# A change to a kernel

A Trainium2 kernel in raw Bass. Each change is traced through the code before it is run; then its result is given, and at the end why.

## The inputs

From the reference program:

~~~python
kernel_name = 'mk_macaron_d1_jaxref_r8_d968ab'
_drawn_inputs = setup_inputs
def setup_inputs(seed: int=0):
    np.random.seed(seed)
    _w = jnp.asarray
    def _L0_attn_setup():
        import jax, jax.numpy as jnp
        import numpy as np
        D_MODEL = 128
        N_HEADS = 4
        N_KV_HEADS = 2
        HEAD_DIM = D_MODEL // N_HEADS
        N_REP = N_HEADS // N_KV_HEADS
        EPS_RMS = 1e-06
        EPS_NORM = 1e-12
        def _rmsnorm(x, w):
            var = jnp.mean(jnp.square(x), axis=-1, keepdims=True)
            return x * jax.lax.rsqrt(var + EPS_RMS) * w
        def _l2norm(x):
            n = jnp.sqrt(jnp.sum(jnp.square(x), axis=-1, keepdims=True))
            return x / jnp.maximum(n, EPS_NORM)
        key = jax.random.key(seed)
        ks = jax.random.split(key, 8)
        B, L = (2, 512)
        s = 0.02
        return {'x': jax.random.normal(ks[0], (B, L, D_MODEL), dtype=jnp.float32), 'norm_w': jnp.ones((D_MODEL,), dtype=jnp.float32), 'Wq': jax.random.normal(ks[1], (D_MODEL, N_HEADS * HEAD_DIM), dtype=jnp.float32) * s, 'Wk': jax.random.normal(ks[2], (D_MODEL, N_KV_HEADS * HEAD_DIM), dtype=jnp.float32) * s, 'Wv': jax.random.normal(ks[3], (D_MODEL, N_KV_HEADS * HEAD_DIM), dtype=jnp.float32) * s, 'Wo': jax.random.normal(ks[4], (N_HEADS * HEAD_DIM, D_MODEL), dtype=jnp.float32) * s, 'gate': jnp.asarray(0.1, dtype=jnp.float32), 'log_temperature': jnp.asarray(np.log(10.0), dtype=jnp.float32)}
    _L0_attn_in = _L0_attn_setup()
    def _L0_ffn_setup():
        import jax, jax.numpy as jnp
        import numpy as np
        DIM = 128
        HIDDEN = 384
        SCALE = 1.0 / 127.0
        def _dequant(w_int, dtype):
            return w_int.astype(dtype) * jnp.asarray(SCALE, dtype)
        key = jax.random.key(seed)
        k_x, k_g, k_u, k_d = jax.random.split(key, 4)
        x = jax.random.normal(k_x, (4, 256, DIM), dtype=jnp.float32)
        w_gate = jax.random.randint(k_g, (HIDDEN, DIM), -127, 128, dtype=jnp.int32)
        w_up = jax.random.randint(k_u, (HIDDEN, DIM), -127, 128, dtype=jnp.int32)
        w_down = jax.random.randint(k_d, (DIM, HIDDEN), -127, 128, dtype=jnp.int32)
        return {'x': x, 'w_gate': w_gate, 'w_up': w_up, 'w_down': w_down}
    _L0_ffn_in = _L0_ffn_setup()
    _d = {'L0_attn_x': _L0_attn_in['x'], 'L0_attn_norm_w': _L0_attn_in['norm_w'], 'L0_attn_Wq': _L0_attn_in['Wq'], 'L0_attn_Wk': _L0_attn_in['Wk'], 'L0_attn_Wv': _L0_attn_in['Wv'], 'L0_attn_Wo': _L0_attn_in['Wo'], 'L0_attn_gate': _L0_attn_in['gate'], 'L0_attn_log_temperature': _L0_attn_in['log_temperature'], 'L0_ffn_w_gate': _L0_ffn_in['w_gate'], 'L0_ffn_w_up': _L0_ffn_in['w_up'], 'L0_ffn_w_down': _L0_ffn_in['w_down']}
    _x0 = _d['L0_attn_x']
    _d['L0_attn_x'] = jax.random.normal(jax.random.fold_in(jax.random.key(seed), 1), (8, 1024, 128), dtype=_x0.dtype)
    del _x0
    return _d
def setup_inputs(seed=0):
    import zlib
    import numpy as np
    out = dict(_drawn_inputs(seed))
    spreads = {'L0_attn_norm_w': (1.0, 0.6)}
    factors = {'L0_attn_Wq': 64.0, 'L0_attn_Wk': 64.0, 'L0_attn_Wv': 64.0, 'L0_attn_Wo': 64.0}
    for name, (base, spread) in spreads.items():
        noise = np.random.default_rng([zlib.crc32(name.encode()), seed]).standard_normal(out[name].shape)
        drawn = base * np.exp(spread * noise) if base else spread * noise
        out[name] = jnp.asarray(drawn.astype(out[name].dtype))
    for name, factor in factors.items():
        out[name] = (out[name] * factor).astype(out[name].dtype)
    return out
~~~

## The kernel

This version passes the check below. Parts that the changes do not touch are left out, as marked.

~~~python
import concourse.bass as bass
from concourse import mybir
from contextlib import ExitStack
dt = mybir.dt
ALU = mybir.AluOpType
ACT = mybir.ActivationFunctionType
AXX = mybir.AxisListType.X
def macaron_kernel(nc, x, norm_w, wq, wk, wv, wo, gate, log_temp, w_gate, w_up, w_down, out):
    f32, f16, bf16, i32 = dt.float32, dt.float16, dt.bfloat16, dt.int32
    P = 128
    B, L, D = x.shape
    HID = w_gate.shape[0]
    NJ = HID // P
    DQ, DK = wq.shape[1], wk.shape[1]
    HD = 32
    NH, NKV = DQ // HD, DK // HD
    NQK = NH + NKV
    TPC = 4
    CH = TPC * P
    NT = B * L // P
    NC = NT // TPC
    TPB = L // P
    QCS = L // CH
    LN_EPS, RMS_EPS, L2_MIN = 1e-5, 1e-6, 1e-12
    QSCALE = 64.0
    MASKED = -3e38
# ... lines 27 to 29 left out
    with ctx:
        def sb(name, shape, d=f32):
            return ctx.enter_context(nc.sbuf_tensor(name, shape, d))
        def sem(name):
            return ctx.enter_context(nc.semaphore(name))
        X = sb("X", [P, NT, D])
# ... lines 36 to 41 left out
        one = sb("one", [P, TPC])
# ... lines 43 to 46 left out
        WT = sb("WT", [P, 2, 3 * NJ, P], f16)
        qkvo = sb("qkvo", [P, DQ + 2 * DK + D])
        QKVO = sb("QKVO", [P, 2, DQ + 2 * DK + D], f16)
        NQKV = DQ + 2 * DK
# ... lines 51 to 67 left out
        MV = [sb(f"MV{i}", [P, TPC, 2]) for i in range(2)]
        RS = [sb(f"RS{i}", [P, TPC]) for i in range(2)]
        XN = [sb(f"XN{i}", [P, TPC, P]) for i in range(2)]
        XS = [sb(f"XS{i}", [P, 2, TPC, P], f16) for i in range(2)]
        XT = [sb(f"XT{i}", [P, 2, CH], f16) for i in range(2)]
        SG = [sb(f"SG{i}", [P, CH]) for i in range(NJ)]
        H = [sb(f"H{i}", [P, CH]) for i in range(NJ)]
        HH = [sb(f"HH{i}", [P, NJ, CH], f16) for i in range(2)]
        HL = [sb(f"HL{i}", [P, NJ, CH], f16) for i in range(2)]
        rv = sb("rv", [P, TPC])
        RMS = sb("RMS", [P, TPC])
        A1 = sb("A1", [P, TPC])
        B1 = sb("B1", [P, TPC])
        SQ = sb("SQ", [P, TPC, NQK * HD])
        SS = [sb(f"SS{i}", [P, TPC, NQK]) for i in range(2)]
        R = [sb(f"R{i}", [P, TPC, NQK]) for i in range(2)]
        QN = sb("QN", [P, TPC, NQK, HD])
        ST = sb("ST", [P, TPC, NQK, 4, HD], f16)
        QT = [sb(f"QT{i}", [P, NH, L], f16) for i in range(2)]
        KT = [sb(f"KT{i}", [P, NKV, L], f16) for i in range(2)]
        V = [sb(f"V{i}", [P, TPB, NQKV]) for i in range(2)]
        PT = [sb(f"PT{i}", [P, NH, CH]) for i in range(2)]
        PVS = sb("PVS", [P, 2, CH])
        RD = sb("RD", [P, CH])
        bridge = sb("bridge", [P, 1])
        ON = sb("ON", [P, CH])
        OH = sb("OH", [P, CH], f16)
        OL = sb("OL", [P, CH], f16)
        bank = [ctx.enter_context(nc.psum_tensor(f"bank{i}", [P, 2, CH], f32)) for i in range(4)]
        GU = bank[0:2]
        XP = bank[2][:, 0, :].bitcast(f16).rearrange("p (s n) -> p s n", s=2)
        DN = [bank[3][:, i, :].rearrange("p (t d) -> p t d", t=TPC) for i in range(2)]
        SP_ = bank[0:2]
        PVD = bank[2][:, :, :]
        MB = [bank[3][:, i, :] for i in range(2)]
        s_xl = [sem(f"s_xl{i}") for i in range(2)]
        s_xin = [sem(f"s_xin{i}") for i in range(2)]
        (s_w, s_wo_in, s_one, s_wready, s_wprep, s_wt, s_wpe, s_kact, s_const) = [sem("s_" + n) for n in (
            "w", "wo_in", "one", "wready", "wprep", "wt", "wpe", "kact", "const")]
        (s_stat, s_rstd, s_xn, s_xh, s_xp, s_xt, s_gu, s_silu, s_h, s_hh, s_hl, s_dn,
         s_res, s_out) = [sem("s_" + n) for n in (
            "stat", "rstd", "xn", "xh", "xp", "xt", "gu", "silu", "h", "hh", "hl", "dn",
            "res", "out")]
        (a_stat, a_rstd, a_coef, a_xn, a_y, a_xh, a_xl, a_sq, a_ss, a_r, a_qn, a_hi, a_h2, a_lo, a_full,
         a_free, a_cp, a_s, a_exp, a_pv, a_pvc, a_rd, a_on, a_oh, a_ol) = [sem("a_" + n) for n in (
            "stat", "rstd", "coef", "xn", "y", "xh", "xl", "sq", "ss", "r", "qn", "hi", "h2", "lo",
            "full", "free", "cp", "s", "exp", "pv", "pvc", "rd", "on", "oh", "ol")]
        block = ctx.enter_context(nc.Block())
        def drive(eng, step, n, head, tail):
            for i in range(head):
                step(i, i)
            with eng.Fori(0, (n - head - tail) // 2) as it:
                for u in range(2):
                    step(head + u, it * 2 + (head + u))
            for i in range(n - tail, n):
                step(i, i)
        def tiles(c):
            return X[:, bass.ds(c * TPC, TPC), :] if not isinstance(c, int) else \
                X[:, c * TPC:(c + 1) * TPC, :]
        def tile(c, t):
            if isinstance(c, int):
                return X[:, c * TPC + t, :]
            return X[:, bass.ds(c * TPC + t, 1), :].rearrange("p t d -> p (t d)")
        def ffn_x_lo(e, k, c, ph):
            e.wait_ge(s_xh, c + NC * ph + 1)
            e.tensor_tensor(XS[k % 2][:, 1, :, :], XN[k % 2][:, :, :], XS[k % 2][:, 0, :, :],
                            ALU.subtract).then_inc(s_xl[k % 2], 2)
        def ffn_dve(e, ph):
            def stats(k, c):
                if ph == 0:
                    e.wait_ge(s_xin[k % 2], (c - k % 2) * 8 + 16)
                g = c + NC * ph
                if k >= 1 or ph:
                    e.wait_ge(s_stat, 2 * g)
                for t in range(TPC):
                    i = e.bn_stats(bns[:, t, :], tile(c, t))
                i.then_inc(s_stat, 1)
            def aggregate(k, c):
                for t in range(TPC):
                    i = e.bn_aggr(MV[k % 2][:, t, :], bns[:, t, :])
                i.then_inc(s_stat, 1)
            def normalise(k, c):
                g = c + NC * ph
                e.wait_ge(s_rstd, 2 * g + 2)
                if k >= 2 or ph:
                    e.wait_ge(s_xl[k % 2], g - k % 2)
                for t in range(TPC):
                    i = e.tensor_scalar(XN[k % 2][:, t, :], tile(c, t), MV[k % 2][:, t, 0:1],
                                        RS[k % 2][:, t:t + 1], ALU.subtract, ALU.mult)
                i.then_inc(s_xn, 1)
            def hidden(k, c, j):
                n = (c + NC * ph) * NJ + j
                q = (k * NJ + j) % 2
                e.wait_ge(s_silu, n + 1)
                if k >= 1 or ph:
                    e.wait_ge(s_hh, n - NJ + 1)
                    e.wait_ge(s_hl, n - NJ + 1)
                e.scalar_tensor_tensor(H[j][:, :], SG[j][:, :], k_isilu[:, 0:1], GU[q][:, 1, :],
                                       ALU.mult, ALU.mult).then_inc(s_h, 1)
            def residual(k, c):
                e.wait_ge(s_dn, c + NC * ph + 1)
                e.scalar_tensor_tensor(tiles(c), DN[k % 2], k_ffn[:, 0:1], tiles(c),
                                       ALU.mult, ALU.add).then_inc(s_res, 1)
            def step(k, c):
                if k + 3 < NC:
                    e.wait_ge(s_stat, 2 * (c + 3 + NC * ph) + 1)
                if k + 2 < NC:
                    normalise(k + 2, c + 2)
                if k + 3 < NC:
                    aggregate(k + 3, c + 3)
                hidden(k, c, 0)
                hidden(k, c, 1)
                if k + 2 < NC and k % 2:
                    ffn_x_lo(e, k + 2, c + 2, ph)
                if k >= 2:
                    residual(k - 2, c - 2)
                hidden(k, c, 2)
                if k + 4 < NC:
                    stats(k + 4, c + 4)
# ... lines 187 to 198 left out
        def ffn_pool(e, ph):
            def rstd(k, c):
                g = c + NC * ph
                e.wait_ge(s_stat, 2 * g + 2)
                if k >= 2 or ph:
                    e.wait_ge(s_xn, g - 1)
                e.tensor_tensor(RS[k % 2][:, :], MV[k % 2][:, :, 1], eps_ln[:, :], ALU.add)\
                    .then_inc(s_rstd, 1)
                e.wait_ge(s_rstd, 2 * g + 1)
                e.tensor_tensor(RS[k % 2][:, :], RS[k % 2][:, :], nhalf[:, 0:TPC], ALU.pow)\
                    .then_inc(s_rstd, 1)
            def h_lo(k, c, j):
                n = (c + NC * ph) * NJ + j
                e.wait_ge(s_hh, n + 1)
                e.tensor_tensor(HL[k % 2][:, j, :], H[j][:, :], HH[k % 2][:, j, :],
                                ALU.subtract).then_inc(s_hl, 1)
            def step(k, c):
                if k >= 1:
                    h_lo(k - 1, c - 1, 1)
                    h_lo(k - 1, c - 1, 2)
                if k + 2 < NC and not k % 2:
                    ffn_x_lo(e, k + 2, c + 2, ph)
                if k + 3 < NC:
                    rstd(k + 3, c + 3)
                h_lo(k, c, 0)
# ... lines 224 to 230 left out
        def ffn_act(e, ph):
            def x_hi(k, c):
                g = c + NC * ph
                e.wait_ge(s_xn, g + 1)
                if k >= 2 or ph:
                    e.wait_ge(s_xp, g - 1)
                e.activation(XS[k % 2][:, 0, :, :], XN[k % 2][:, :, :], ACT.Copy).then_inc(s_xh, 1)
            def xt_out(k, c):
                e.wait_ge(s_xp, c + NC * ph + 1)
                e.activation(XT[k % 2][:, :, :], XP, ACT.Copy).then_inc(s_xt, 1)
            def silu(k, c, j):
                n = (c + NC * ph) * NJ + j
                q = (k * NJ + j) % 2
                e.wait_ge(s_gu, n + 1)
                if k >= 1 or ph:
                    e.wait_ge(s_h, n - NJ + 1)
                e.activation(SG[j][:, :], GU[q][:, 0, :], ACT.Silu, scale=k_silu[:, 0:1])\
                    .then_inc(s_silu, 1)
            def h_hi(k, c, j):
                n = (c + NC * ph) * NJ + j
                e.wait_ge(s_h, n + 1)
                if j == 0 and (k >= 2 or ph):
                    e.wait_ge(s_dn, c + NC * ph - 1)
                e.activation(HH[k % 2][:, j, :], H[j][:, :], ACT.Copy)\
                    .then_inc(s_hh, 1)
            def step(k, c):
                if k >= 1:
                    h_hi(k - 1, c - 1, 2)
                silu(k, c, 0)
                if k + 2 < NC:
                    x_hi(k + 2, c + 2)
                silu(k, c, 1)
                h_hi(k, c, 0)
                silu(k, c, 2)
                if k + 1 < NC:
                    xt_out(k + 1, c + 1)
                h_hi(k, c, 1)
# ... lines 268 to 272 left out
        def ffn_pe(e, ph, low):
            def x_t(k, c):
                g = c + NC * ph
                e.wait_ge(s_xl[k % 2], g - k % 2 + 2)
                if k >= 1 or ph:
                    e.wait_ge(s_xt, g)
                for part in range(2):
                    for t in range(TPC):
                        i = e.transpose(XP[:, part, t * P:(t + 1) * P], XS[k % 2][:, part, t, :],
                                        ident16[:, :])
                i.then_inc(s_xp, 1)
# ... lines 284 to 296 left out
            def down(k, c):
# ... lines 298 to 309 left out
                i.then_inc(s_dn, 1)
            def step(k, c):
                for j in range(NJ):
                    gate_up(k, c, j)
                    if j == 1 and k + 1 < NC:
                        x_t(k + 1, c + 1)
                if k >= 1:
                    down(k - 1, c - 1)
            x_t(0, 0)
            drive(e, step, NC, 4, 4)
            down(NC - 1, NC - 1)
        groups = [(qc, i) for qc in range(QCS) for i in range(TPC * (qc + 1))]
        NG = len(groups)
        G0 = TPC
        USES = {2: [("x", 0)], 3: [("qkv", 0, 0), ("qkv", 0, 1), ("x", 1)],
                4: [("qkv", 1, 0), ("qkv", 1, 1)], 5: [("wo", 1)],
                7: [("t", 0, 0), ("t", 0, 1)], 8: [("t", 0, 2), ("wo", 0)],
                10: [("t", 1, 0), ("t", 1, 1)], 11: [("t", 1, 2)]}
        FIRST = [("x", 0), ("qkv", 0, 0), ("qkv", 0, 1), ("x", 1), ("qkv", 1, 0), ("qkv", 1, 1)] + \
                [("t", h, j) for h in range(2) for j in range(3)]
        def uses_in(k, g):
            return [u for u in USES.get(g, [])
                    if not (u[0] != "wo" and k == B - 1) and not (u == ("wo", 1) and k == 0)]
        seq = [(None, u) for u in FIRST] + [(k, u) for k in range(B) for g in range(NG)
                                            for u in uses_in(k, g)] + [(B, ("wo", 1))]
        reads = {a_cp: 0, a_free: 0}
        USE = {}
        for n, (k, u) in enumerate(seq):
            s = a_cp if u[0] == "qkv" else a_free
            reads[s] += 1
            USE[k, u] = (n, s, reads[s])
        PER = {a_cp: 4, a_free: 10, a_full: 14}
        def at_batch(s, k, b, v):
            return v if k is None or isinstance(b, int) else v + (b - k) * PER[s]
        def await_full(e, k, b, u):
            n = USE[k, u][0]
            e.wait_ge(a_full, at_batch(a_full, k, b, n + 1))
            return MB[n % 2]
        def await_read(e, k, b, u):
            n, s, v = USE[k, u]
            e.wait_ge(s, at_batch(s, k, b, v))
        def width(g):
            qc, i = groups[g]
            return CH - max(0, i - TPC * qc) * P
        def att_pe(e):
            def scores(k, b, g, hp):
# ... lines 356 to 358 left out
                G = b * NG + g
                if k * NG + g >= 1:
                    e.wait_ge(a_exp, 2 * G + hp - 1)
                if hp == 0 and i == 0:
                    u = ("t", qc, 2)
                    await_read(e, *((k - 1, b - 1) if k else (None, None)), u)
                diag = i >= TPC * qc
                for h in range(2):
# ... lines 367 to 374 left out
            def weigh(k, b, g):
                qc, i = groups[g]
                n = width(g)
                G = b * NG + g
                e.wait_ge(a_exp, 2 * G + 2)
                if i == 0 and k * QCS + qc >= 1:
                    e.wait_ge(a_pvc, b * QCS + qc)
                done = i >= TPC * qc
                for h in range(NH):
                    v0 = DQ + DK + HD * (h // 2)
                    e.matmul(PVD[HD * h:HD * h + HD, 0, CH - n:CH], V[k % 2][:, i, v0:v0 + HD],
                             PT[g % 2][:, h, 0:n], start=i == 0, stop=done, skip_group_check=True)
                for h in range(NH):
                    i_ = e.matmul(PVD[HD * h:HD * h + HD, 1, CH - n:CH], ones32[:, :],
                                  PT[g % 2][:, h, 0:n], start=i == 0, stop=done,
                                  skip_group_check=True)
                i_.then_inc(a_pv, 1)
            def use(k, b, u):
                rb = 0 if k is None else b + 1 if u[0] != "wo" else b - u[1]
                n = USE[k, u][0]
                q = n % 2
                if n >= 2:
                    pk, pu = seq[n - 2]
                    if k is None or isinstance(b, int):
                        await_read(e, pk, pk, pu)
                    else:
                        await_read(e, pk, b + (pk - k), pu)
                m16 = MB[q].bitcast(f16)
                if u[0] == "x":
                    half = u[1]
                    e.wait_ge(a_xl, rb * 2 + half + 1)
                    for part in range(2):
                        for t in range(TPC):
                            i_ = e.transpose(m16[:, (part * TPC + t) * P:(part * TPC + t + 1) * P],
                                             XS[half][:, part, t, :], ident16[:, :])
                elif u[0] == "qkv":
                    half = u[1]
                    await_read(e, k, b, ("x", half))
                    for t in range(2):
                        tt = 2 * u[2] + t
                        for a, (xp, wp) in enumerate([(0, 0), (1, 0), (0, 1)]):
                            i_ = e.matmul(MB[q][:, t * NQKV:(t + 1) * NQKV],
                                          XT[half][:, xp, tt * P:(tt + 1) * P],
                                          QKVO[:, wp, 0:NQKV], start=a == 0, stop=a == 2)
                elif u[0] == "t":
                    e.wait_ge(a_lo, rb * 2 + u[1] + 1)
                    e.wait_ge(a_h2, rb * 2 + u[1] + 1)
                    for h in range(2):
                        for t in range(TPC):
                            i_ = e.transpose(
                                m16[:, (h * TPC + t) * P:(h * TPC + t + 1) * P],
                                ST[:, t, 2 * u[2] + h, :, :].rearrange("p s d -> p (s d)"),
                                ident16[:, :])
                else:
                    e.wait_ge(a_ol, rb * 2 + u[1] + 1)
                    for t in range(TPC):
                        for a, (o_, wp) in enumerate([(OH, 0), (OL, 0), (OH, 1)]):
                            i_ = e.matmul(MB[q][:, t * P:(t + 1) * P], o_[:, t * P:(t + 1) * P],
                                          QKVO[:, wp, NQKV:], start=a == 0, stop=a == 2)
                i_.then_inc(a_full, 1)
            for u in FIRST:
                use(None, None, u)
            scores(0, 0, 0, 0)
            scores(0, 0, 0, 1)
            def step(k, b):
                for g in range(NG):
                    if g + 1 < NG:
                        scores(k, b, g + 1, 0)
                        scores(k, b, g + 1, 1)
                    elif k + 1 < B:
                        scores(k + 1, b + 1, 0, 0)
                        scores(k + 1, b + 1, 0, 1)
                    weigh(k, b, g)
                    for u in uses_in(k, g):
                        use(k, b, u)
            drive(e, step, B, 1, 1)
            use(B, B, ("wo", 1))
        def att_act(e):
            def exps(k, b, g):
                n = width(g)
                G = b * NG + g
                for hp in range(2):
                    e.wait_ge(a_s, 2 * G + hp + 1)
                    if hp == 0 and k * NG + g >= 2:
                        e.wait_ge(a_pv, G - 1)
                    e.activation(PT[g % 2][:, 2 * hp:2 * hp + 2, 0:n], SP_[hp][:, :, 0:n], ACT.Exp,
                                 scale=k_exp[:, 0:1]).then_inc(a_exp, 1)
            def x_hi(m, half):
                e.wait_ge(a_xn, m + 1)
                e.activation(XS[half][:, 0, :, :], XN[half][:, :, :], ACT.Copy).then_inc(a_xh, 1)
            def qkv_out(kk, m, k, b, half):
                for c in range(2):
                    src = await_full(e, k, b, ("qkv", half, c))
                    t0 = half * TPC + 2 * c
                    e.activation(V[kk % 2][:, t0:t0 + 2, :], src.rearrange("p (t n) -> p t n", t=2),
                                 ACT.Copy).then_inc(a_cp, 1)
                await_read(e, k, b, ("qkv", half, 1))
                t0 = half * TPC
                if not (isinstance(m, int) and m < 1):
                    e.wait_ge(a_ss, 2 * m - 1)
                e.activation(SQ[:, :, :], V[kk % 2][:, t0:t0 + TPC, 0:DQ + DK], ACT.Square)\
                    .then_inc(a_sq, 1)
            def stack_hi(m):
                e.wait_ge(a_qn, m + 1)
                e.activation(ST[:, :, :, 0, :], QN[:, :, :, :], ACT.Copy).then_inc(a_hi, 1)
            def o_hi(m):
                e.wait_ge(a_on, m + 1)
                e.activation(OH[:, :], ON[:, :], ACT.Copy).then_inc(a_oh, 1)
            def pv_out(m, G, first=False):
                e.wait_ge(a_pv, G)
                if not first:
                    e.wait_ge(a_on, m)
                e.activation(PVS[:, :, :], PVD, ACT.Copy).then_inc(a_pvc, 1)
            for half in range(2):
                x_hi(half, half)
            for half in range(2):
                qkv_out(0, half, None, None, half)
            for half in range(2):
                stack_hi(half)
            exps(0, 0, 0)
            def step(k, b):
                m0 = 2 * (b + 1)
                for g in range(NG):
                    if g == 0 and k >= 1:
                        pv_out(b * 2 - 1, b * NG)
                    if g == G0:
                        pv_out(b * 2, b * NG + G0, k == 0)
                    if g + 1 < NG:
                        exps(k, b, g + 1)
                    elif k + 1 < B:
                        exps(k + 1, b + 1, 0)
                    if g == 4 and k >= 1:
                        o_hi(b * 2 - 1)
                    if g == 7:
                        o_hi(b * 2)
                    if k + 1 < B:
                        if g in (1, 2):
                            x_hi(m0 + g - 1, g - 1)
                        if g in (3, 5):
                            qkv_out(k + 1, m0 + (g == 5), k, b, int(g == 5))
                        if g in (6, 8):
                            stack_hi(m0 + (g == 8))
            drive(e, step, B, 1, 1)
            pv_out(B * 2 - 1, B * NG)
            o_hi(B * 2 - 1)
        def att_pool(e):
            def rstds(m, first):
                e.wait_ge(a_stat, 2 * m + 2)
                if not first:
                    e.wait_ge(a_xn, m)
                    e.wait_ge(a_y, m)
                e.tensor_tensor(rv[:, :], MV[0][:, :, 1], eps_ln[:, :], ALU.add).then_inc(a_coef, 1)
                e.wait_ge(a_coef, 5 * m + 1)
                e.tensor_tensor(RMS[:, :], rv[:, :], eps_rms[:, :], ALU.mult).then_inc(a_coef, 1)
                e.wait_ge(a_coef, 5 * m + 2)
                e.tensor_tensor(RMS[:, :], RMS[:, :], MV[0][:, :, 1], ALU.add)
                e.tensor_tensor(rv[:, :], rv[:, :], nhalf[:, 0:TPC], ALU.pow).then_inc(a_coef, 1)
                e.wait_ge(a_coef, 5 * m + 3)
                e.tensor_tensor(RMS[:, :], RMS[:, :], nhalf[:, 0:TPC], ALU.pow).then_inc(a_rstd, 1)
                e.tensor_tensor(A1[:, :], rv[:, :], one[:, :], ALU.add).then_inc(a_coef, 1)
                e.tensor_tensor(B1[:, :], rv[:, :], MV[0][:, :, 0], ALU.mult).then_inc(a_coef, 1)
            def x_lo(m, half):
                e.wait_ge(a_xh, m + 1)
                e.tensor_tensor(XS[half][:, 1, :, :], XN[half][:, :, :], XS[half][:, 0, :, :],
                                ALU.subtract).then_inc(a_xl, 1)
            def norms(m, half):
                e.wait_ge(a_ss, 2 * m + 2)
                if not (isinstance(m, int) and m < 2):
                    e.wait_ge(a_qn, m - 1)
                e.tensor_tensor(R[half][:, :, :], SS[half][:, :, :],
                                nhalf[:, :].rearrange("p (t h) -> p t h", t=TPC), ALU.pow)\
                    .then_inc(a_r, 1)
            def stack_lo(m):
                e.wait_ge(a_hi, m + 1)
                e.tensor_tensor(ST[:, :, 0:NH, 2, :], QN[:, :, 0:NH, :], ST[:, :, 0:NH, 0, :],
                                ALU.subtract)
                e.tensor_tensor(ST[:, :, NH:NQK, 1, :], QN[:, :, NH:NQK, :],
                                ST[:, :, NH:NQK, 0, :], ALU.subtract).then_inc(a_lo, 1)
            def o_lo(m):
                e.wait_ge(a_oh, m + 1)
                e.tensor_tensor(OL[:, :], ON[:, :], OH[:, :], ALU.subtract).then_inc(a_ol, 1)
            for half in range(2):
                rstds(half, half == 0)
                x_lo(half, half)
            norms(0, 0)
            norms(1, 1)
            stack_lo(0)
            stack_lo(1)
            def step(k, b):
                m0 = 2 * (b + 1)
                nxt = k + 1 < B
                if nxt:
                    rstds(m0, False)
                    x_lo(m0, 0)
                    rstds(m0 + 1, False)
                    x_lo(m0 + 1, 1)
                if k >= 1:
                    o_lo(b * 2 - 1)
                if nxt:
                    norms(m0, 0)
                    norms(m0 + 1, 1)
                    stack_lo(m0)
                o_lo(b * 2)
                if nxt:
                    stack_lo(m0 + 1)
            drive(e, step, B, 1, 1)
            o_lo(B * 2 - 1)
        def att_dve(e):
            def stats(m, c, first=False):
                if not first:
                    e.wait_ge(a_coef, 5 * m)
                    e.wait_ge(a_stat, 2 * m)
                for t in range(TPC):
                    i = e.bn_stats(bns[:, t, :], tile(c, t))
                i.then_inc(a_stat, 1)
                e.wait_ge(a_stat, 2 * m + 1)
                e.memset(bridge[:, :], 0.0)
                for t in range(TPC):
                    i = e.bn_aggr(MV[0][:, t, :], bns[:, t, :])
                i.then_inc(a_stat, 1)
            def normalise(m, c, half):
                e.wait_ge(a_rstd, m + 1)
                if not (isinstance(m, int) and m < 2):
                    e.wait_ge(a_xl, m - 1)
                for t in range(TPC):
                    i = e.tensor_scalar(XN[half][:, t, :], tile(c, t), MV[0][:, t, 0:1],
                                        RMS[:, t:t + 1], ALU.subtract, ALU.mult)
                i.then_inc(a_xn, 1)
            def add_norm(m, c):
                e.wait_ge(a_coef, 5 * m + 5)
                e.wait_ge(a_xn, m + 1)
                for t in range(TPC):
                    i = e.tensor_scalar(tile(c, t), tile(c, t), A1[:, t:t + 1], B1[:, t:t + 1],
                                        ALU.mult, ALU.subtract)
                i.then_inc(a_y, 1)
            def xt_out(k, b, half):
                src = await_full(e, k, b, ("x", half))
                e.tensor_copy(XT[half][:, :, :], src.bitcast(f16).rearrange("p (s n) -> p s n", s=2))\
                    .then_inc(a_free, 1)
            def sums(m, half):
                e.wait_ge(a_sq, m + 1)
                if not (isinstance(m, int) and m < 2):
                    e.wait_ge(a_r, m - 1)
                e.tensor_reduce(SS[half][:, :, :], SQ[:, :, :].rearrange("p t (h d) -> p t h d", d=HD),
                                AXX, ALU.add).then_inc(a_ss, 1)
                e.wait_ge(a_ss, 2 * m + 1)
                e.tensor_scalar(SS[half][:, :, :], SS[half][:, :, :], 1.0 / (QSCALE * QSCALE), k_lim[:, 0:1],
                                ALU.mult, ALU.max).then_inc(a_ss, 1)
            def unit(kk, m, half):
                e.wait_ge(a_r, m + 1)
                e.wait_ge(a_lo, m)
                t0 = half * TPC
                e.tensor_tensor(
                    QN[:, :, :, :],
                    V[kk % 2][:, t0:t0 + TPC, 0:DQ + DK].rearrange("p t (h d) -> p t h d", d=HD),
                    R[half][:, :, :].unsqueeze(3).to_broadcast([P, TPC, NQK, HD]), ALU.mult)\
                    .then_inc(a_qn, 1)
            def stack_hi2(m):
                e.wait_ge(a_hi, m + 1)
                e.tensor_copy(ST[:, :, 0:NH, 1, :], ST[:, :, 0:NH, 0, :])
                e.tensor_copy(ST[:, :, NH:NQK, 2, :], ST[:, :, NH:NQK, 0, :]).then_inc(a_h2, 1)
            def t_out(kk, k, b, half, j):
                src = await_full(e, k, b, ("t", half, j)).bitcast(f16)
                src = src.rearrange("p (h n) -> p h n", h=2)
                cols = slice(half * CH, half * CH + CH)
                dst = QT[kk % 2][:, 2 * j:2 * j + 2, cols] if j < 2 else KT[kk % 2][:, :, cols]
                e.tensor_copy(dst, src).then_inc(a_free, 1)
            def o_norm(m, first=False):
                e.wait_ge(a_pvc, m + 1)
                if not first:
                    e.wait_ge(a_ol, m)
                e.reciprocal(RD[:, :], PVS[:, 1, :]).then_inc(a_rd, 1)
                e.wait_ge(a_rd, m + 1)
                e.tensor_tensor(ON[:, :], PVS[:, 0, :], RD[:, :], ALU.mult).then_inc(a_on, 1)
            def wo_out(k, b, u, c):
                src = await_full(e, k, b, u).rearrange("p (t d) -> p t d", t=TPC)
                e.scalar_tensor_tensor(tiles(c), src, k_wo[:, 0:1], tiles(c), ALU.mult, ALU.add)\
                    .then_inc(a_free, 1)
            for half in range(2):
                stats(half, half, half == 0)
                normalise(half, half, half)
                add_norm(half, half)
                xt_out(None, None, half)
            sums(0, 0)
            sums(1, 1)
            for half in range(2):
                unit(0, half, half)
                stack_hi2(half)
                for j in range(3):
                    t_out(0, None, None, half, j)
            def step(k, b):
                m0 = (b + 1) * 2
                nxt = k + 1 < B
                if nxt:
                    stats(m0, m0)
                    normalise(m0, m0, 0)
                    add_norm(m0, m0)
                    stats(m0 + 1, m0 + 1)
                    normalise(m0 + 1, m0 + 1, 1)
                    xt_out(k, b, 0)
                    add_norm(m0 + 1, m0 + 1)
                    xt_out(k, b, 1)
                if k >= 1:
                    o_norm(b * 2 - 1)
                if nxt:
                    sums(m0, 0)
                    sums(m0 + 1, 1)
                if k >= 1:
                    wo_out(k, b, ("wo", 1), b * 2 - 1)
                if nxt:
                    unit(k + 1, m0, 0)
                    stack_hi2(m0)
                o_norm(b * 2, k == 0)
                if nxt:
                    for j in range(3):
                        t_out(k + 1, k, b, 0, j)
                    unit(k + 1, m0 + 1, 1)
                    stack_hi2(m0 + 1)
                wo_out(k, b, ("wo", 0), b * 2)
                if nxt:
                    for j in range(3):
                        t_out(k + 1, k, b, 1, j)
            drive(e, step, B, 1, 1)
            o_norm(B * 2 - 1)
            wo_out(B, B, ("wo", 1), B * 2 - 1)
        def at(v):
            return [[0, P], [1, 1]]
# ... lines 702 to 720 left out
        def _(e):
# ... lines 722 to 726 left out
            e.memset(eps_ln[:, :], LN_EPS)
            e.memset(eps_rms[:, :], RMS_EPS)
            e.memset(one[:, :], 1.0)
            e.memset(ST[:, :, :, 3, :], 0.0).then_inc(s_const, 1)
            e.wait_ge(s_const, 1)
            e.memset(ST[:, :, NH:NQK, 3, 0:1], 1.0)
            for m in (ident16, ident32):
                e.affine_select(out=m[:, :], in_=m[:, :], compare_op=ALU.not_equal, fill=1.0, base=0,
                                pattern=[[-1, P]], channel_multiplier=1)
            e.affine_select(out=causal[:, :], in_=causal[:, :], compare_op=ALU.is_ge, fill=MASKED,
                            base=0, pattern=[[1, P]], channel_multiplier=-1).then_inc(s_const, 1)
            ffn_pool(e, 0)
            att_pool(e)
            ffn_pool(e, 1)
        @block.scalar
        def _(e):
            e.dma_start(qkvo[:, 0:DQ], wq).then_inc(s_wo_in, 16)
            e.dma_start(qkvo[:, DQ:DQ + DK], wk).then_inc(s_wo_in, 16)
            e.dma_start(qkvo[:, DQ + DK:NQKV], wv).then_inc(s_wo_in, 16)
            e.dma_start(qkvo[:, NQKV:], wo).then_inc(s_wo_in, 16)
            e.dma_start(normw[:, :], norm_w.rearrange("(p a) -> p a", a=1)).then_inc(s_wo_in, 16)
            e.dma_start(gate_t[:, :], bass.AP(gate.tensor, 0, at(0))).then_inc(s_wo_in, 16)
# ... lines 749 to 756 left out
        def _(e):
            n = [0]
            def link(i):
                n[0] += 1
                i.then_inc(s_one, 1)
                e.wait_ge(s_one, n[0])
# ... lines 763 to 776 left out
            link(e.tensor_scalar(m4[:, 2:3].bitcast(i32), m4[:, 1:2].bitcast(i32), 0x7f800000, None,
                                 ALU.bitwise_and))
            e.tensor_scalar(m4[:, 3:4], m4[:, 2:3], 2.0, None, ALU.mult).then_inc(s_wprep, 1)
            e.wait_ge(s_wpe, 2)
            link(e.tensor_copy(pw[:, :], bank[1][:, 0, 0:4]))
# ... lines 782 to 792 left out
            link(e.tensor_reduce(lo1[:, :], bank[1][0:1, 1, 0:P], AXX, ALU.max))
            e.tensor_scalar(loflag[:, :], lo1[:, :], 0.0, None, ALU.is_gt).then_inc(s_wprep, 1)
            w16 = WT[:, :, :, :].rearrange("p s j n -> p (s j) n")
            for r in range(3):
# ... lines 797 to 814 left out
            e.tensor_scalar(k_exp[:, :], k_exp[:, :], 1.0 / (QSCALE * QSCALE), None, ALU.mult)\
                .then_inc(s_wready, 1)
            e.wait_ge(s_const, 2)
            ffn_dve(e, 0)
            att_dve(e)
            ffn_dve(e, 1)
        @block.tensor
        def _(e):
            e.wait_ge(s_const, 2)
            e.wait_ge(s_wprep, 1)
            e.matmul(bank[0][0:4, 0, 0:P], colmax[:, :], ident32[:, :], is_transpose=True,
# ... lines 826 to 840 left out
            def ffn(ph):
                with e.If(low > 0):
                    ffn_pe(e, ph, 1)
                with e.Else():
                    ffn_pe(e, ph, 0)
            ffn(0)
            e.wait_ge(s_res, NC)
            att_pe(e)
            await_read(e, B, B, ("wo", 1))
            ffn(1)
_INS = ["L0_attn_x", "L0_attn_norm_w", "L0_attn_Wq", "L0_attn_Wk", "L0_attn_Wv", "L0_attn_Wo",
        "L0_attn_gate", "L0_attn_log_temperature", "L0_ffn_w_gate", "L0_ffn_w_up", "L0_ffn_w_down"]
def kernel(**inputs):
# ... lines 854 to 858 left out
    for name in _INS:
# ... lines 860 to 863 left out
        args.append(nc.dram_tensor(f"in_{name}", a.shape, mybir.dt.from_np(a.dtype),
                                   kind="ExternalInput").ap())
    shape = arrays["in_L0_attn_x"].shape
    args.append(nc.dram_tensor("result", shape, mybir.dt.float32, kind="ExternalOutput").ap())
# ... lines 868 to 871 left out
~~~

## The check

Each version is built for the chip and then run in the instruction-level simulator with its race detector on. The run must end, and the outputs must be finite and agree with the reference within bounds. A version can fail by a data race, a semaphore race, a deadlock, NaN or inf, wrong values, a read of memory that it has not written, or a refusal by the build. The simulator fills memory that was never written with NaN and refuses most reads of bytes that still belong to an earlier tile.

## Change 1, to the kernel above

~~~diff
--- before.py
+++ after.py
@@ -76,13 +76,13 @@
         HL = [sb(f"HL{i}", [P, NJ, CH], f16) for i in range(2)]
         rv = sb("rv", [P, TPC])
         RMS = sb("RMS", [P, TPC])
-        A1 = sb("A1", [P, TPC])
-        B1 = sb("B1", [P, TPC])
+        A1 = [sb(f"A1{i}", [P, TPC]) for i in range(2)]
+        B1 = [sb(f"B1{i}", [P, TPC]) for i in range(2)]
         SQ = sb("SQ", [P, TPC, NQK * HD])
         SS = [sb(f"SS{i}", [P, TPC, NQK]) for i in range(2)]
         R = [sb(f"R{i}", [P, TPC, NQK]) for i in range(2)]
-        QN = sb("QN", [P, TPC, NQK, HD])
-        ST = sb("ST", [P, TPC, NQK, 4, HD], f16)
+        QN = [sb(f"QN{i}", [P, TPC, NQK, HD]) for i in range(2)]
+        ST = [sb(f"ST{i}", [P, TPC, NQK, 4, HD], f16) for i in range(2)]
         QT = [sb(f"QT{i}", [P, NH, L], f16) for i in range(2)]
         KT = [sb(f"KT{i}", [P, NKV, L], f16) for i in range(2)]
         V = [sb(f"V{i}", [P, TPB, NQKV]) for i in range(2)]
@@ -321,11 +321,11 @@
         groups = [(qc, i) for qc in range(QCS) for i in range(TPC * (qc + 1))]
         NG = len(groups)
         G0 = TPC
-        USES = {2: [("x", 0)], 3: [("qkv", 0, 0), ("qkv", 0, 1), ("x", 1)],
-                4: [("qkv", 1, 0), ("qkv", 1, 1)], 5: [("wo", 1)],
+        USES = {0: [("x", 0), ("x", 1)], 1: [("qkv", 0, 0), ("qkv", 0, 1)],
+                2: [("qkv", 1, 0), ("qkv", 1, 1)], 3: [("wo", 1)],
                 7: [("t", 0, 0), ("t", 0, 1)], 8: [("t", 0, 2), ("wo", 0)],
                 10: [("t", 1, 0), ("t", 1, 1)], 11: [("t", 1, 2)]}
-        FIRST = [("x", 0), ("qkv", 0, 0), ("qkv", 0, 1), ("x", 1), ("qkv", 1, 0), ("qkv", 1, 1)] + \
+        FIRST = [("x", 0), ("x", 1)] + [("qkv", h, c) for h in range(2) for c in range(2)] + \
                 [("t", h, j) for h in range(2) for j in range(3)]
         def uses_in(k, g):
             return [u for u in USES.get(g, [])
@@ -423,7 +423,7 @@
                         for t in range(TPC):
                             i_ = e.transpose(
                                 m16[:, (h * TPC + t) * P:(h * TPC + t + 1) * P],
-                                ST[:, t, 2 * u[2] + h, :, :].rearrange("p s d -> p (s d)"),
+                                ST[u[1]][:, t, 2 * u[2] + h, :, :].rearrange("p s d -> p (s d)"),
                                 ident16[:, :])
                 else:
                     e.wait_ge(a_ol, rb * 2 + u[1] + 1)
@@ -447,7 +447,7 @@
                     weigh(k, b, g)
                     for u in uses_in(k, g):
                         use(k, b, u)
-            drive(e, step, B, 1, 1)
+            drive(e, step, B, 1, 3)
             use(B, B, ("wo", 1))
         def att_act(e):
             def exps(k, b, g):
@@ -459,8 +459,10 @@
                         e.wait_ge(a_pv, G - 1)
                     e.activation(PT[g % 2][:, 2 * hp:2 * hp + 2, 0:n], SP_[hp][:, :, 0:n], ACT.Exp,
                                  scale=k_exp[:, 0:1]).then_inc(a_exp, 1)
-            def x_hi(m, half):
+            def x_hi(m, half, k, b):
                 e.wait_ge(a_xn, m + 1)
+                if m is not half:
+                    await_full(e, k, b, ("x", half))
                 e.activation(XS[half][:, 0, :, :], XN[half][:, :, :], ACT.Copy).then_inc(a_xh, 1)
             def qkv_out(kk, m, k, b, half):
                 for c in range(2):
@@ -474,9 +476,9 @@
                     e.wait_ge(a_ss, 2 * m - 1)
                 e.activation(SQ[:, :, :], V[kk % 2][:, t0:t0 + TPC, 0:DQ + DK], ACT.Square)\
                     .then_inc(a_sq, 1)
-            def stack_hi(m):
+            def stack_hi(m, half):
                 e.wait_ge(a_qn, m + 1)
-                e.activation(ST[:, :, :, 0, :], QN[:, :, :, :], ACT.Copy).then_inc(a_hi, 1)
+                e.activation(ST[half][:, :, :, 0, :], QN[half][:, :, :, :], ACT.Copy).then_inc(a_hi, 1)
             def o_hi(m):
                 e.wait_ge(a_on, m + 1)
                 e.activation(OH[:, :], ON[:, :], ACT.Copy).then_inc(a_oh, 1)
@@ -486,11 +488,13 @@
                     e.wait_ge(a_on, m)
                 e.activation(PVS[:, :, :], PVD, ACT.Copy).then_inc(a_pvc, 1)
             for half in range(2):
-                x_hi(half, half)
+                x_hi(half, half, None, None)
             for half in range(2):
                 qkv_out(0, half, None, None, half)
             for half in range(2):
-                stack_hi(half)
+                stack_hi(half, half)
+            for half in range(2):
+                x_hi(2 + half, half, None, None)
             exps(0, 0, 0)
             def step(k, b):
                 m0 = 2 * (b + 1)
@@ -503,26 +507,27 @@
                         exps(k, b, g + 1)
                     elif k + 1 < B:
                         exps(k + 1, b + 1, 0)
-                    if g == 4 and k >= 1:
+                    if g == 2 and k >= 1:
                         o_hi(b * 2 - 1)
-                    if g == 7:
+                    if g == 6:
                         o_hi(b * 2)
                     if k + 1 < B:
                         if g in (1, 2):
-                            x_hi(m0 + g - 1, g - 1)
-                        if g in (3, 5):
-                            qkv_out(k + 1, m0 + (g == 5), k, b, int(g == 5))
-                        if g in (6, 8):
-                            stack_hi(m0 + (g == 8))
-            drive(e, step, B, 1, 1)
+                            qkv_out(k + 1, m0 + (g == 2), k, b, int(g == 2))
+                        if g in (5, 8):
+                            stack_hi(m0 + (g == 8), int(g == 8))
+                    if k + 2 < B and g in (9, 10):
+                        x_hi(m0 + 2 + (g == 10), int(g == 10), k, b)
+            drive(e, step, B, 1, 3)
             pv_out(B * 2 - 1, B * NG)
             o_hi(B * 2 - 1)
         def att_pool(e):
-            def rstds(m, first):
+            def rstds(m, half, first=False):
                 e.wait_ge(a_stat, 2 * m + 2)
                 if not first:
                     e.wait_ge(a_xn, m)
-                    e.wait_ge(a_y, m)
+                if not (isinstance(m, int) and m < 2):
+                    e.wait_ge(a_y, m - 1)
                 e.tensor_tensor(rv[:, :], MV[0][:, :, 1], eps_ln[:, :], ALU.add).then_inc(a_coef, 1)
                 e.wait_ge(a_coef, 5 * m + 1)
                 e.tensor_tensor(RMS[:, :], rv[:, :], eps_rms[:, :], ALU.mult).then_inc(a_coef, 1)
@@ -531,8 +536,8 @@
                 e.tensor_tensor(rv[:, :], rv[:, :], nhalf[:, 0:TPC], ALU.pow).then_inc(a_coef, 1)
                 e.wait_ge(a_coef, 5 * m + 3)
                 e.tensor_tensor(RMS[:, :], RMS[:, :], nhalf[:, 0:TPC], ALU.pow).then_inc(a_rstd, 1)
-                e.tensor_tensor(A1[:, :], rv[:, :], one[:, :], ALU.add).then_inc(a_coef, 1)
-                e.tensor_tensor(B1[:, :], rv[:, :], MV[0][:, :, 0], ALU.mult).then_inc(a_coef, 1)
+                e.tensor_tensor(A1[half][:, :], rv[:, :], one[:, :], ALU.add).then_inc(a_coef, 1)
+                e.tensor_tensor(B1[half][:, :], rv[:, :], MV[0][:, :, 0], ALU.mult).then_inc(a_coef, 1)
             def x_lo(m, half):
                 e.wait_ge(a_xh, m + 1)
                 e.tensor_tensor(XS[half][:, 1, :, :], XN[half][:, :, :], XS[half][:, 0, :, :],
@@ -544,40 +549,42 @@
                 e.tensor_tensor(R[half][:, :, :], SS[half][:, :, :],
                                 nhalf[:, :].rearrange("p (t h) -> p t h", t=TPC), ALU.pow)\
                     .then_inc(a_r, 1)
-            def stack_lo(m):
+            def stack_lo(m, half):
                 e.wait_ge(a_hi, m + 1)
-                e.tensor_tensor(ST[:, :, 0:NH, 2, :], QN[:, :, 0:NH, :], ST[:, :, 0:NH, 0, :],
-                                ALU.subtract)
-                e.tensor_tensor(ST[:, :, NH:NQK, 1, :], QN[:, :, NH:NQK, :],
-                                ST[:, :, NH:NQK, 0, :], ALU.subtract).then_inc(a_lo, 1)
+                e.tensor_tensor(ST[half][:, :, 0:NH, 2, :], QN[half][:, :, 0:NH, :],
+                                ST[half][:, :, 0:NH, 0, :], ALU.subtract)
+                e.tensor_tensor(ST[half][:, :, NH:NQK, 1, :], QN[half][:, :, NH:NQK, :],
+                                ST[half][:, :, NH:NQK, 0, :], ALU.subtract).then_inc(a_lo, 1)
             def o_lo(m):
                 e.wait_ge(a_oh, m + 1)
                 e.tensor_tensor(OL[:, :], ON[:, :], OH[:, :], ALU.subtract).then_inc(a_ol, 1)
             for half in range(2):
-                rstds(half, half == 0)
+                rstds(half, half, half == 0)
                 x_lo(half, half)
             norms(0, 0)
             norms(1, 1)
-            stack_lo(0)
-            stack_lo(1)
+            stack_lo(0, 0)
+            stack_lo(1, 1)
+            for half in range(2):
+                rstds(2 + half, half)
+                x_lo(2 + half, half)
             def step(k, b):
                 m0 = 2 * (b + 1)
                 nxt = k + 1 < B
-                if nxt:
-                    rstds(m0, False)
-                    x_lo(m0, 0)
-                    rstds(m0 + 1, False)
-                    x_lo(m0 + 1, 1)
                 if k >= 1:
                     o_lo(b * 2 - 1)
                 if nxt:
                     norms(m0, 0)
                     norms(m0 + 1, 1)
-                    stack_lo(m0)
+                    stack_lo(m0, 0)
                 o_lo(b * 2)
                 if nxt:
-                    stack_lo(m0 + 1)
-            drive(e, step, B, 1, 1)
+                    stack_lo(m0 + 1, 1)
+                if k + 2 < B:
+                    for half in range(2):
+                        rstds(m0 + 2 + half, half)
+                        x_lo(m0 + 2 + half, half)
+            drive(e, step, B, 1, 3)
             o_lo(B * 2 - 1)
         def att_dve(e):
             def stats(m, c, first=False):
@@ -600,11 +607,11 @@
                     i = e.tensor_scalar(XN[half][:, t, :], tile(c, t), MV[0][:, t, 0:1],
                                         RMS[:, t:t + 1], ALU.subtract, ALU.mult)
                 i.then_inc(a_xn, 1)
-            def add_norm(m, c):
+            def add_norm(m, c, half):
                 e.wait_ge(a_coef, 5 * m + 5)
                 e.wait_ge(a_xn, m + 1)
                 for t in range(TPC):
-                    i = e.tensor_scalar(tile(c, t), tile(c, t), A1[:, t:t + 1], B1[:, t:t + 1],
+                    i = e.tensor_scalar(tile(c, t), tile(c, t), A1[half][:, t:t + 1], B1[half][:, t:t + 1],
                                         ALU.mult, ALU.subtract)
                 i.then_inc(a_y, 1)
             def xt_out(k, b, half):
@@ -622,17 +629,18 @@
                                 ALU.mult, ALU.max).then_inc(a_ss, 1)
             def unit(kk, m, half):
                 e.wait_ge(a_r, m + 1)
-                e.wait_ge(a_lo, m)
+                if not (isinstance(m, int) and m < 2):
+                    e.wait_ge(a_lo, m - 1)
                 t0 = half * TPC
                 e.tensor_tensor(
-                    QN[:, :, :, :],
+                    QN[half][:, :, :, :],
                     V[kk % 2][:, t0:t0 + TPC, 0:DQ + DK].rearrange("p t (h d) -> p t h d", d=HD),
                     R[half][:, :, :].unsqueeze(3).to_broadcast([P, TPC, NQK, HD]), ALU.mult)\
                     .then_inc(a_qn, 1)
-            def stack_hi2(m):
+            def stack_hi2(m, half):
                 e.wait_ge(a_hi, m + 1)
-                e.tensor_copy(ST[:, :, 0:NH, 1, :], ST[:, :, 0:NH, 0, :])
-                e.tensor_copy(ST[:, :, NH:NQK, 2, :], ST[:, :, NH:NQK, 0, :]).then_inc(a_h2, 1)
+                e.tensor_copy(ST[half][:, :, 0:NH, 1, :], ST[half][:, :, 0:NH, 0, :])
+                e.tensor_copy(ST[half][:, :, NH:NQK, 2, :], ST[half][:, :, NH:NQK, 0, :]).then_inc(a_h2, 1)
             def t_out(kk, k, b, half, j):
                 src = await_full(e, k, b, ("t", half, j)).bitcast(f16)
                 src = src.rearrange("p (h n) -> p h n", h=2)
@@ -653,26 +661,25 @@
             for half in range(2):
                 stats(half, half, half == 0)
                 normalise(half, half, half)
-                add_norm(half, half)
+                add_norm(half, half, half)
+            for half in range(2):
                 xt_out(None, None, half)
             sums(0, 0)
             sums(1, 1)
             for half in range(2):
                 unit(0, half, half)
-                stack_hi2(half)
+                stack_hi2(half, half)
                 for j in range(3):
                     t_out(0, None, None, half, j)
+            for half in range(2):
+                stats(2 + half, 2 + half)
+                normalise(2 + half, 2 + half, half)
+                add_norm(2 + half, 2 + half, half)
             def step(k, b):
                 m0 = (b + 1) * 2
                 nxt = k + 1 < B
                 if nxt:
-                    stats(m0, m0)
-                    normalise(m0, m0, 0)
-                    add_norm(m0, m0)
-                    stats(m0 + 1, m0 + 1)
-                    normalise(m0 + 1, m0 + 1, 1)
                     xt_out(k, b, 0)
-                    add_norm(m0 + 1, m0 + 1)
                     xt_out(k, b, 1)
                 if k >= 1:
                     o_norm(b * 2 - 1)
@@ -683,18 +690,29 @@
                     wo_out(k, b, ("wo", 1), b * 2 - 1)
                 if nxt:
                     unit(k + 1, m0, 0)
-                    stack_hi2(m0)
+                    stack_hi2(m0, 0)
                 o_norm(b * 2, k == 0)
                 if nxt:
+                    unit(k + 1, m0 + 1, 1)
+                    stack_hi2(m0 + 1, 1)
                     for j in range(3):
                         t_out(k + 1, k, b, 0, j)
-                    unit(k + 1, m0 + 1, 1)
-                    stack_hi2(m0 + 1)
                 wo_out(k, b, ("wo", 0), b * 2)
+                if k + 2 < B:
+                    stats(m0 + 2, m0 + 2)
+                    normalise(m0 + 2, m0 + 2, 0)
+                    stats(m0 + 3, m0 + 3)
                 if nxt:
-                    for j in range(3):
+                    for j in range(2):
                         t_out(k + 1, k, b, 1, j)
-            drive(e, step, B, 1, 1)
+                if k + 2 < B:
+                    normalise(m0 + 3, m0 + 3, 1)
+                if nxt:
+                    t_out(k + 1, k, b, 1, 2)
+                if k + 2 < B:
+                    add_norm(m0 + 2, m0 + 2, 0)
+                    add_norm(m0 + 3, m0 + 3, 1)
+            drive(e, step, B, 1, 3)
             o_norm(B * 2 - 1)
             wo_out(B, B, ("wo", 1), B * 2 - 1)
         def at(v):
@@ -727,9 +745,11 @@
             e.memset(eps_ln[:, :], LN_EPS)
             e.memset(eps_rms[:, :], RMS_EPS)
             e.memset(one[:, :], 1.0)
-            e.memset(ST[:, :, :, 3, :], 0.0).then_inc(s_const, 1)
+            e.memset(ST[0][:, :, :, 3, :], 0.0)
+            e.memset(ST[1][:, :, :, 3, :], 0.0).then_inc(s_const, 1)
             e.wait_ge(s_const, 1)
-            e.memset(ST[:, :, NH:NQK, 3, 0:1], 1.0)
+            e.memset(ST[0][:, :, NH:NQK, 3, 0:1], 1.0)
+            e.memset(ST[1][:, :, NH:NQK, 3, 0:1], 1.0)
             for m in (ident16, ident32):
                 e.affine_select(out=m[:, :], in_=m[:, :], compare_op=ALU.not_equal, fill=1.0, base=0,
                                 pattern=[[-1, P]], channel_multiplier=1)
~~~

### Trace

1. Hunks in order.
 - A1, B1, QN, ST become pairs indexed by half.
 - USES/FIRST: x0,x1 move to g0, the qkv pairs to g1 and g2, wo1 to g3; this renumbers MB and a_full.
 - PE reads `ST[u[1]]`; every attention `drive` tail goes from 1 to 3.
 - ACT: x_hi gains an a_full wait and runs a batch further ahead (g9, g10); stack_hi is halved and moved to g5/g8; o_hi moves to g2/g6; prologue adds x_hi(2), x_hi(3).
 - Pool: rstds waits `a_y, m - 1`; rstds/x_lo move to the step's end for m0+2, m0+3; stack_lo halved.
 - DVE: add_norm halved, unit's a_lo wait is m-1, stats/normalise/add_norm move to the step's end, unit and stack_hi2 of half 1 precede t_out of half 0.
 - Memsets of ST are doubled.

2. Constants: B=8, QCS=2, NG=12, groups g0-3 and g4-11. `drive(...,1,3)` gives k=0, two loop trips with k=1,2 (b=1..4), then 5, 6, 7. `k + 2 < B` holds for 0..5, so the work for m0+2 reaches batch 7 at k=5 (m=14, 15). In the loop k is 1 or 2, true for b up to 4 as well.

3. Counting. FIRST holds n=0..11; batch 0 adds 13 (no wo1), batches 1..6 add 14: x0 x1 q00 q01 q10 q11 wo1 t00 t01 t02 wo0 t10 t11 t12. That is 14 a_full, 4 a_cp, 10 a_free, matching PER. Does pk=0 give a wrong value at k=1, b=3? x0's n-2 is t11 of batch 0, and `b + (pk - k)` = 2 gives USE+20; from t11 of batch 0 to t11 of batch 2 there are 20 a_free reads. Correct. The MB parity is also kept, 14 and 28 being even.

4. `if m is not half: await_full(...)`. The first prologue calls pass the same int object, so no wait; x_hi(2,0) waits a_full 1, x_hi(3,1) waits 2. In step 0, x_hi(4) waits for n=12, a_full 13, which is PE's transposes of m=2. They are the last PE readers of XS[0], and PE itself waited a_xl for them, so Pool's x_lo(2) is finished with XS too. x_lo then follows a_xh. XS is covered.

5. XN: normalise(m0+2) waits `a_xl, m - 1`, that is x_lo(m0), itself after ACT's x_hi(m0). The old content is consumed.

6. A1/B1: rstds(m) writes A1[m%2] after a_y ≥ m-1, so add_norm(m-2) has read it. rv stays single: does rstds(m) overwrite rv under B1(m-1)? It waits a_stat 2m+2, and stats(m) waited `a_coef, 5 * m`, which counts B1(m-1). Closed. RMS is covered by a_xn ≥ m.

7. MV[0] on DVE: the new order is normalise(m0+2), then stats(m0+3) with no add_norm, hence no a_xn wait, between them. Does bn_aggr(m0+3) write MV[0] under normalise's read? stats issues four bn_stats and then waits `a_stat, 2 * m + 1`, whose increment comes from an instruction behind normalise on the same queue. The Trainium skill says VectorE's queue is strict FIFO, and that a held-free neighbour is only unsafe without a semaphore; here the semaphore of a later instruction must fire before bn_aggr issues. The bridge memset is also between. Pool's reads of MV are ended by a_coef 5m. bns is ordered by a_stat 2m. No race here.

8. add_norm(m0+2) after rstds(m0+3) has run: A1[0]/B1[0] are untouched by half 1, a_coef only grows past 5m+5, and a_xn ≥ m+1 ends the read of X by normalise. wo_out touches X tiles of batch b, add_norm those of b+2. Disjoint.

9. QN/ST. unit(m) waits a_lo ≥ m-1, so stack_lo(m-2) is done, and it had waited for a_hi(m-2). stack_hi(m) overwrites ST[half], which PE transposed for m-2: it waits a_qn m+1 from unit(m), which on DVE follows t_out of m-2, each of which waited a_full. PE's reads are over. Slot 3 of both ST tiles is memset before `s_const` reaches 2, which PE waits for; the column of ones follows the s_const 1 wait.

10. Deadlock, prologue. DVE does m=0, 1, both xt_out, sums, then unit/t_out. PE x1 needs a_xl 2, which needs x_hi(1) and normalise(1); none wants xt_out. normalise(3) needs rstds(3), behind x_lo(2), behind ACT x_hi(2), which follows stack_hi(1) and needs a_xn 3 from normalise(2). It drains, and then exps(0,0,0) starts.

11. Deadlock, start of a middle step. PE g0 x0 needs x_lo(m0), done the step before, and the read of t11; x1 needs the read of t12. DVE xt_out follows; PE g1 qkv, ACT g1 qkv_out after exps(2); PE q10 needs a_cp of q00. ACT g2 `o_hi(b * 2 - 1)` needs o_norm(2b-1), whose a_pvc comes from pv_out at ACT g0. qkv_out(m0+1) needs a_ss 2m0+1 from sums(m0) after that o_norm. Pool's first o_lo then passes and norms follow.

12. The tight place: stack_hi2(m0+1,1) now precedes t_out(0,*). It waits for ACT's stack_hi at g8, after exps(9). Can PE be stuck before scores(9)? At PE g8 scores(9) comes before weigh(8) and before t02, the use that waits for DVE's read of t00. exps(9) wants a_pv ≥ 12b+8, weighs through g7, issued before t00. unit(m0+1) has already raised a_qn. So ACT reaches stack_hi, DVE continues, t02 gets its bank. No cycle.

13. End of step. x_hi(m0+2) at ACT g9 needs normalise(m0+2), after wo_out(wo0) from PE g8, with rstds(m0+2) after stack_lo(m0+1). normalise(m0+3) needs x_lo(m0+2) and comes after t10, t11 from PE g10; that PE work needs exps(10), issued at ACT g9 ahead of x_hi. ACT g10 issues exps(11) before x_hi(m0+3). PE g11's t12 needs only t10's read. It runs through.

14. OH: o_hi(2b) at g6 overwrites what wo1 reads at PE g3; it waits a_on 2b+1 from o_norm(2b), which DVE issues after wo_out(wo1). Safe. o_hi(2b-1) at g2 follows an o_norm behind the previous wo0 read. Likewise safe.

15. Tail: k=6 fills batch 7 without prefetch; k=7 has wo1 and wo0 only, with n-2 equal to t11 and t12 of batch 6, both read. Space: growth is about 9.0 KiB (QN 3072, ST 6144, A1/B1 32 bytes) on visible tiles near 154 KiB, against about 208; the unseen small tiles leave wide room.

16. scores, gate_up and parts of the FFN code are left out; the edits do not alter them. No fault was found. The riskiest new access is the MV[0] rewrite of step 7, closed by `e.wait_ge(a_stat, 2 * m + 1)`, next to the stack_hi2 order of step 12, closed by scores(9) preceding t02. The forecast is a pass.

Verdict before the run: it passes the check (chance of passing: 86 in 100).

### Result

The version passed the check.

## Why change 1 passed

A near version deadlocked:

~~~text
DeadlockException: Deadlock detected!
simulate(): machine quiescent with 14 timeline(s) still parked — deadlock:
  Core 0: ACT waits for DVE, DVE waits for ACT.
  The program has branches, so an instruction said to be still to come may never run.
  Core 0: ACT is stuck at I-1140 (EventSemaphore, just before kernel.py:466): a_xn (Sem130) is 2 and must be >= 3. DVE I-2922 (TensorScalarPtr, kernel.py:607) would add 1, but comes 26 instructions after I-2885, where DVE is stuck; 9 more instructions would add to it.
  Core 0: DVE is stuck at I-2885 (TensorCopy, kernel.py:641): a_hi (Sem138) is 0 and must 
~~~

From that version to this one (the hunks that bear on the fault; 11 others are left out):

~~~diff
--- before.py
+++ after.py
@@ -493,7 +493,7 @@
                 qkv_out(0, half, None, None, half)
             for half in range(2):
+                stack_hi(half, half)
+            for half in range(2):
                 x_hi(2 + half, half, None, None)
-            for half in range(2):
-                stack_hi(half)
             exps(0, 0, 0)
             def step(k, b):
~~~

The change could most easily have broken in the attention prologue, where ACT and DVE each wait for the other's earlier work. On DVE, `stack_hi2(half, half)` for halves 0 and 1 comes before the added `normalise(2 + half, 2 + half, half)`. On ACT, `stack_hi(half, half)` therefore has to come before `x_hi(2 + half, half, None, None)`, as it does here. `stack_hi(0)` and `stack_hi(1)` raise a_hi to 2, DVE passes `e.wait_ge(a_hi, m + 1)` for both halves, goes on to `normalise(2)`, and a_xn reaches 3 for `x_hi(2)`.

The near version had the two ACT loops the other way round. Its message fits exactly: ACT waits for a_xn to be 3 while it is 2, and the TensorScalarPtr that would add 1 stands 26 instructions behind DVE's stuck TensorCopy. That copy waits on a_hi, which is 0; its target is cut off, but `m + 1` with m = 0 gives 1. ACT's `stack_hi(0)`, which would raise a_hi, is queued behind the blocked `x_hi(2)`. The rule comes from the code and the message: each engine's waits block everything after them on its stream, so two streams must not each be stopped at a wait whose producer is queued behind the wait at which the other is stopped.

The pairing of ST is a separate need of the new order `stack_hi2(m0 + 1, 1)` before half 0's `t_out`; the pairing of QN goes with the relaxed `e.wait_ge(a_lo, m - 1)` in `unit`. No run shown gets far enough to test a single ST with that order.

On a chip. No chip run of this version is shown, and a pass in the simulator leaves that open.

The trace in hindsight. The forecast was right. Step 10 decided it: it follows `x_hi(2)` after `stack_hi(1)` to a_xn 3, but does not say that `normalise(2)` sits behind `stack_hi2(0)` and `stack_hi2(1)` on DVE, the link the near version closed into a cycle.

Step 7, "only unsafe without a semaphore", misstates the page: it says DRAIN does not make a read-after-write safe, and names one intervening op or strict ordering as remedies too. Step 8, "wo_out touches X tiles of batch b", omits `("wo", 1), b * 2 - 1`, which is batch b-1; still disjoint from b+2. Step 13, "needs only t10's read", omits the a_lo and a_h2 waits in `use`, which t10 has already met with the same targets, so its conclusion stands.

The pass settles, in the simulator, the MV[0] reuse and the step 12 order. Step 16 sets the left-out lines aside.

To carry over. When a later batch's work is hoisted into the prologue of several engines, check for each new wait that its producer on the other engine is not queued behind a wait that this engine's own later instructions must satisfy.
